# A change to a kernel

A Trainium2 kernel in raw Bass. Each change is traced through the code before it is run; then its result is given, and at the end why.

## The kernel

This version passes the check below. Parts that the changes do not touch are left out, as marked.

~~~python
from contextlib import ExitStack
import concourse.bass as bass
from concourse import mybir
ALU = mybir.AluOpType
ACT = mybir.ActivationFunctionType
F32 = mybir.dt.float32
BF16 = mybir.dt.bfloat16
AX_X = mybir.AxisListType.X
P = 128
BANK = 512
class Stage:
    def __init__(self, sem):
        self.sem, self.n = sem, 0
    def mark(self, ins, by=1):
        ins.then_inc(self.sem, by)
        self.n += by
        return self.n
def build(nc, x, ctxT, in_projT, ssm_par, x_projT, dt_projT, gate0T, up0T, down0T,
          gate1T, sh_upT, sh_down, grp1, ident_in, sel3_in, tri_in, sel64_in, steps_in, out):
    NL = 2
    B, L = 4, 256
    TOK = B * L
    TT = TOK // P
    C = x.shape[1]
    KC = C // P
    DI = in_projT.shape[2]
    ND = DI // P
    NS = 16
    DR = dt_projT.shape[1]
    HALF = TOK // 2
    E0 = up0T.shape[0]
    H0 = down0T.shape[1] * down0T.shape[2]
    HP = down0T.shape[1]
    HK = down0T.shape[2]
    TOPK0 = 4
    E1 = gate1T.shape[2]
    NG = grp1.shape[0]
    TOPK1 = 6
    CAP = 128
    EPS = 1e-5
    RING = 2
    STEPS = 2 * NS
    NB = (TOPK0 * TOK + E0 * (P - 1)) // P
    WR = 3
    BODY = 6
    BSTEP = 4
    with ExitStack() as ctx:
        def sb(name, shape, dt=F32):
            return ctx.enter_context(nc.sbuf_tensor(name, shape, dt))
        def sem(name):
            return ctx.enter_context(nc.semaphore(name))
        ps = ctx.enter_context(nc.psum_tensor("ps", [P, 8, BANK], F32))
# ... lines 53 to 58 left out
        inp = sb("inp", [P, NL, DI])
        par = sb("par", [P, NL, ND, 8])
        alog = sb("alog", [P, NL, ND, NS])
        xpr = sb("xpr", [P, NL, ND, P])
        dtp_w = sb("dtp_w", [DR, NL, DI])
        gate0 = sb("gate0", [P, KC, E0])
        gate1 = sb("gate1", [P, KC, E1])
        shu = sb("shu", [P, KC, P])
        shd = sb("shd", [P // 2, C])
        u, delta, du = sb("u", [P, ND, TOK]), sb("delta", [P, ND, TOK]), sb("du", [P, ND, TOK])
        bc3 = sb("bc3", [P, TOK], BF16)
        negA = sb("negA", [P, NL, ND, NS])
        diagD = sb("diagD", [P, ND, P])
        dtlo = sb("dtlo", [DR, TOK])
        t0 = sb("t0", [P, ND, TOK])
        t1 = sb("t1", [P, ND, TOK])
        dA = sb("dA", [P, RING, ND, HALF])
        dBu = sb("dBu", [P, RING, ND, HALF])
        hs = sb("hs", [P, RING, ND, HALF])
# ... lines 78 to 86 left out
        xnT = sb("xnT", [P, KC, TOK])
# ... lines 88 to 92 left out
        rsum = sb("rsum", [P, TT])
        need = sb("need", [P, TT])
        first1 = sb("first1", [P, TT, E1])
        first0 = sb("first0", [P, TT, E0])
        maskb = sb("maskb", [P, TT, E1], BF16)
        w2x = dBu[:, 0, :, :].rearrange("p d (j a e) -> p (d j) a e", a=2, e=E1)
        wp12 = sb("wp12", [P, TOK], BF16)
        wp3 = sb("wp3", [P, TOK], BF16)
        wtmp, wmid = y1[:, 0, :], y1[0:E1, 1, :].bitcast(BF16)[:, 0:TOK]
        ug0 = sb("ug0", [P, WR, KC, 2 * H0])
        dn0 = sb("dn0", [HP, WR, HK, C])
        th, pg, hx, hT = (sb(n, [P, RING, BANK]) for n in ("th", "pg", "hx", "hT"))
        xd_sb = sb("xd_sb", [P, 3, C])
        xdT = sb("xdT", [P, RING, KC, P])
        ysb = sb("ysb", [P, RING, C])
        steps = sb("steps", [P, 96])
        slot_f = sb("slot_f", [P, TOPK0, TT])
        slot_u = sb("slot_u", [P, TOPK0, TT], mybir.dt.uint32)
        wk = sb("wk", [P, TOPK0, TT])
        nblk = sb("nblk", [P, E0])
# ... lines 113 to 116 left out
        I32 = mybir.dt.int32
        blk_need = sb("blk_need", [1, 64], I32)
        blk_ring = sb("blk_ring", [1, 64], I32)
        end_i = sb("end_i", [1, E0], I32)
        zero = ysb[:, 0, :]
        gb = delta[:, :, :].rearrange("p d (r c) -> p (d r) c", c=C)
        xd = nc.dram_tensor("xd", ((NB + 1) * P, C), F32, kind="Internal").ap()
        yd = nc.dram_tensor("yd", (NB * P, C), F32, kind="Internal").ap()
        GR = 4
        g1w = ug0[:, :, :, :].rearrange("p w k n -> p (w k n)")[:, 0:GR * grp1.shape[2]].rearrange("p (g n) -> p g n", g=GR)
        s_in = [sem(f"s_in{i}") for i in range(6)]
        s_w = [sem(f"s_w{i}") for i in range(WR)]
        s_xd = [sem(f"s_xd{i}") for i in range(3)]
        s_y = [sem(f"s_y{i}") for i in range(RING)]
        s_gb = [sem(f"s_gb{i}") for i in range(8)]
        s_zero, s_scat = sem("s_zero"), sem("s_scat")
        s_g1 = [sem(f"s_g1{i}") for i in range(GR)]
        s_store = sem("s_store")
        pe_s, act_s, dve_s, pool_s = Stage(sem("pe_s")), Stage(sem("act_s")), Stage(sem("dve_s")), Stage(sem("pool_s"))
        b_ready, c_ready = sem("b_ready"), sem("c_ready")
        da_ready, csb_ready = sem("da_ready"), sem("csb_ready")
        dbu_done, scan_done = sem("dbu_done"), sem("scan_done")
        hc_done, y_done = sem("hc_done"), sem("y_done")
        bc_ps, bc_sb = sem("bc_ps"), sem("bc_sb")
        w_loaded = sem("w_loaded")
        x_turned, xdT_ready = sem("x_turned"), sem("xdT_ready")
        up_done, th_done, p_done, h_done = sem("up_done"), sem("th_done"), sem("p_done"), sem("h_done")
        h_turned, hT_ready, dn_done, y_evac = sem("h_turned"), sem("hT_ready"), sem("dn_done"), sem("y_evac")
        da1, dbu1, scan1, hc1, add1 = (sem(n) for n in ("da1", "dbu1", "scan1", "hc1", "add1"))
        s_comb = sem("s_comb")
        g_g, g_v, g_w, g_th, g_p, g_q, g_h, g_dn = (sem(f"g_{n}") for n in
            ("g", "v", "w", "th", "p", "q", "h", "dn"))
        block = ctx.enter_context(nc.Block())
        x_t = x.rearrange("(j p) c -> p j c", p=P)
        out_t = out.rearrange("(j p) c -> p j c", p=P)
        def places(*names):
            return {n: i + 1 for i, n in enumerate(" ".join(names).split())}
        PE = places("xin0 xdbl0 dtp0 y_init0 y_init1 y_all0 yT0 xnT0 logit0 xin1 pos0 xdbl1 dtp1",
                    "yT1 xnT1 logit1 pos1 wT1 sh_up0 sh_up1 sh_dn0 sh_dn1 ffn1")
        AC = places("negA th_u0 dtlo0 abs0 e0 ln0 zth0 ex0 th_u1 dtlo1 abs1 e1 ln1 y1init",
                    "zth1 ex1 sh_th0 sh_th1")
        DVE = places("zero conv0 u0 bc0 v0 w0 delta0 du0 consts zstat0 zh0 G0 yz0 xnew0 nstat0 xn0 xnT0",
                     "lsub0 sel0 slots0 blocks0 route0 conv1 u1 bc1 v1 w1 delta1 du1 combined",
                     "zstat1 zh1 G1 yz1 xnew1 nstat1 xn1 xnT1 lsub1 sel1 route1 wparts1 sh_h0 sh_h1 out")
        POOL = places("zero zr0 nr0 y1 zr1 nr1")
        def has(i, c):
            return not isinstance(i, int) or 0 <= BODY * i + c < NB
        def nth(i, c):
            return i * BODY + c
        def per(i, c, ring):
            return i * (BODY // ring) + c // ring
        BODIES = 2 * NS // BSTEP
        def bodies(eng, body):
            for h in range(2):
                first = h * BODIES // 2
                last = first + BODIES // 2 - h
                with eng.Fori(first, last) as i:
                    body(i, h, (i - first) * BSTEP)
                if h == 1:
                    body(BODIES - 1, h, NS - BSTEP)
        @block.sync
        def _(sp):
            sp.dma_start(ctx_sb[:, :], ctxT).then_inc(s_in[0], 16)
            sp.dma_start(inp[:, :, :], in_projT.rearrange("k p d -> p k d")).then_inc(s_in[0], 16)
            sp.dma_start(par[:, :, :, :], ssm_par[:, :, :, 0:8]).then_inc(s_in[0], 16)
            sp.dma_start(alog[:, :, :, :], ssm_par[:, :, :, 8:8 + NS]).then_inc(s_in[1], 16)
            sp.dma_start(xpr[:, :, :, :], x_projT).then_inc(s_in[1], 16)
            sp.dma_start(dtp_w[:, :, :], dt_projT.rearrange("k r d -> r k d")).then_inc(s_in[1], 16)
            sp.dma_start(ident[:, :], ident_in).then_inc(s_in[2], 16)
            sp.dma_start(sel3[:, :], sel3_in).then_inc(s_in[2], 16)
            sp.dma_start(xs[:, :, :], x_t).then_inc(s_in[3], 16)
            sp.dma_start(tri[:, :, :], tri_in).then_inc(s_in[4], 16)
            sp.dma_start(sel64[:, :], sel64_in).then_inc(s_in[4], 16)
            sp.dma_start(gate0[:, :, :], gate0T).then_inc(s_in[4], 16)
            sp.dma_start(gate1[:, :, :], gate1T).then_inc(s_in[4], 16)
            sp.dma_start(shu[:, :, :], sh_upT).then_inc(s_in[4], 16)
            sp.dma_start(shd[:, :], sh_down).then_inc(s_in[4], 16)
            sp.dma_start(steps[:, :], steps_in).then_inc(s_in[5], 16)
            sp.wait_ge(dve_s.sem, DVE["zero"])
            sp.dma_start(xd.rearrange("(b p) c -> p b c", p=P), zero[:, :].unsqueeze(1).to_broadcast([P, NB + 1, C])).then_inc(s_zero, 16)
            def load_expert(e, q):
                sp.dma_start(ug0[:, q, :, :], up0T[bass.ds(e, 1), :, :, :].rearrange("o p k n -> (o p) k n")).then_inc(s_w[q], 16)
                sp.dma_start(dn0[:, q, :, :], down0T[bass.ds(e, 1), :, :, :].rearrange("o p k n -> (o p) k n")).then_inc(s_w[q], 16)
            for q in range(WR):
                load_expert(q, q)
            for q in range(WR):
                sp.wait_ge(s_w[q], 32)
                sp.sem_inc(w_loaded, 1)
            sp.wait_ge(dve_s.sem, DVE["blocks0"])
            def next_expert(i, q):
                e = i * WR + q
                sp.wait_ge(dn_done, sp.value_load(end_i[0:1, bass.ds(e - WR, 1)], min_val=1, max_val=NB + 1))
                load_expert(e, q)
                sp.wait_ge(s_w[q], i * 32 + 32)
                sp.sem_inc(w_loaded, 1)
            with sp.Fori(1, E0 // WR) as i:
                for q in range(WR):
                    next_expert(i, q)
            for e in range(E0 // WR * WR, E0):
                next_expert(E0 // WR, e % WR)
            sp.wait_ge(dn_done, NB + 1)
            for q in range(GR):
                sp.dma_start(g1w[:, q, :], grp1[q]).then_inc(s_g1[q], 16)
            with sp.Fori(1, NG // GR) as i:
                for q in range(GR):
                    sp.wait_ge(g_dn, (i * GR + q - GR + 1) * 2)
                    sp.dma_start(g1w[:, q, :], grp1[bass.ds(i * GR + q, 1), :, :].rearrange("o p n -> (o p) n")).then_inc(s_g1[q], 16)
            sp.wait_ge(dve_s.sem, DVE["out"])
            sp.dma_start(out_t, xs[:, :, :]).then_inc(s_store, 16)
            sp.wait_ge(s_store, 16)
        @block.tensor
        def _(pe):
            def mark(ins, name):
                assert PE[name] == pe_s.n + 1, name
                pe_s.mark(ins)
            def project_in(k):
                for d in range(ND):
                    for h in range(2):
                        ins = pe.matmul(ps[:, 2 * d + h, :], inp[:, k, d * P:(d + 1) * P],
                                        ctx_sb[:, h * HALF:(h + 1) * HALF], start=True, stop=True)
                mark(ins, f"xin{k}")
            def prep(k):
                pe.wait_ge(dve_s.sem, DVE[f"u{k}"])
                for h in range(2):
                    for d in range(ND):
                        ins = pe.matmul(ps[:, 4 + h, :], xpr[:, k, d, :], u[:, d, h * HALF:(h + 1) * HALF],
                                        start=(d == 0), stop=(d == ND - 1))
                mark(ins, f"xdbl{k}")
                pe.wait_ge(act_s.sem, AC[f"dtlo{k}"])
                for d in range(ND):
                    for h in range(2):
# ... lines 248 to 250 left out
            def rep(h, n, q, S):
                rhs = bc3[:, h * HALF:(h + 1) * HALF]
                pe.wait_ge(dbu_done, S + 1)
                pe.matmul(ps[:, 4 + q, :], sel3[:, bass.ds(n, 1)].to_broadcast([P, P]), rhs,
                          start=True, stop=True).then_inc(b_ready, 1)
                pe.wait_ge(csb_ready, S + 1)
                pe.matmul(ps[:, 6 + q, :], sel3[:, bass.ds(n + NS, 1)].to_broadcast([P, P]), rhs,
                          start=True, stop=True).then_inc(c_ready, 1)
            def ysum(h, q, S):
                pe.wait_ge(hc_done, S + RING + 1)
                for d in range(ND):
                    ins = pe.matmul(ps[:, 2 * h + d, :], ident[:, :], hC[:, q, d, :],
                                    start=False, stop=True, skip_group_check=True)
                ins.then_inc(y_done, 1)
            def mixer0():
                for h in range(2):
                    base = h * NS
                    if h == 0:
                        pe.wait_ge(dve_s.sem, DVE["consts"])
                    for d in range(ND):
                        ins = pe.matmul(ps[:, 2 * h + d, :], diagD[:, d, :],
# ... lines 272 to 297 left out
            def logits(k, gate, E):
                pe.wait_ge(dve_s.sem, DVE[f"xnT{k}"])
                pe.wait_ge(s_in[4], 6 * 16)
                for j in range(TT):
                    for c in range(KC):
                        ins = pe.matmul(ps[:, 4, j * E:(j + 1) * E], xnT[:, c, j * P:(j + 1) * P], gate[:, c, :],
                                        start=(c == 0), stop=(c == KC - 1))
                mark(ins, f"logit{k}")
            def table(t, i, c, high):
                return pe.value_load(t[0:1, bass.ds(nth(i, c), 1)], min_val=0, max_val=high)
            ug_flat = ug0[:, :, :, :].rearrange("p w k n -> p (w k n)")
            dn_flat = dn0[:, :, :, :].rearrange("p w k n -> p (w k n)")
            def expert_of(i, c):
                if not has(i, c):
                    return None
                return table(blk_need, i, c, E0), table(blk_ring, i, c, WR - 1)
            def up(i, c, held, w):
                if c >= RING or not isinstance(i, int):
                    pe.wait_ge(h_done, nth(i, c) - RING + 1)
                pe.wait_ge(xdT_ready, nth(i, c) + 1)
                pe.wait_ge(w_loaded, held)
                for part in range(2):
                    for kc in range(KC):
                        ins = pe.matmul(ps[:, 2 * part + c % 2, 0:H0], xdT[:, c % 2, kc, :],
                                        ug_flat[:, bass.ds(w * (KC * 2 * H0) + (kc * 2 + part) * H0, H0)],
                                        start=(kc == 0), stop=(kc == KC - 1))
                ins.then_inc(up_done, 1)
            def turn_x(i, c):
                if not has(i, c):
                    return
                pe.wait_ge(s_xd[c % 3], per(i, c, 3) * 16 + 16)
                if c >= 1 or not isinstance(i, int):
                    pe.wait_ge(xdT_ready, nth(i, c))
                for kc in range(KC):
                    ins = pe.transpose(ps[:, 6, kc * P:(kc + 1) * P], xd_sb[:, c % 3, kc * P:(kc + 1) * P], ident[:, :])
                ins.then_inc(x_turned, 1)
            def turn_h(i, c):
                if not has(i, c):
                    return
                pe.wait_ge(h_done, nth(i, c) + 1)
                if c >= 1 or not isinstance(i, int):
                    pe.wait_ge(hT_ready, nth(i, c))
                for m in range(HK):
                    ins = pe.transpose(ps[0:HP, 4, m * P:(m + 1) * P], hx[:, c % 2, m * HP:(m + 1) * HP], ident[:, :])
                ins.then_inc(h_turned, 1)
            def down(i, c, w):
                pe.wait_ge(hT_ready, nth(i, c) + 1)
                pe.wait_ge(y_evac, nth(i, c) + 1)
                for m in range(HK):
                    ins = pe.matmul(ps[:, 5, 0:C], hT[0:HP, c % 2, m * P:(m + 1) * P],
                                    dn_flat[:, bass.ds(w * (HK * C) + m * C, C)],
                                    start=(m == 0), stop=(m == HK - 1))
                ins.then_inc(dn_done, 1)
            def rep1(i, h, n, item):
                m, is_c = item // 2, item % 2
                pe.wait_ge(bc_sb, i * (2 * BSTEP) + item + 1)
                pe.matmul(ps[:, 7, :], sel3[:, bass.ds(n + m + NS * is_c, 1)].to_broadcast([P, P]),
                          bc3[:, h * HALF:(h + 1) * HALF], start=True, stop=True).then_inc(bc_ps, 1)
            def body(i, h, n):
                items = list(range(2 * BSTEP))
# ... lines 358 to 374 left out
            def ffn0():
                pe.wait_ge(dve_s.sem, DVE["du1"])
                pe.sem_inc(dn_done, 1)
                turn_x(0, 0)
                up(0, 0, *expert_of(0, 0))
                turn_x(0, 1)
                up(0, 1, *expert_of(0, 1))
                turn_x(0, 2)
                turn_h(0, 0)
                bodies(pe, body)
            def shared1():
                for h in range(2):
                    if h == 1:
                        pe.wait_ge(dve_s.sem, DVE["sh_h0"])
                    for c in range(KC):
                        ins = pe.matmul(ps[:, 4, :], shu[:, c, :], xnT[:, c, h * HALF:(h + 1) * HALF],
                                        start=(c == 0), stop=(c == KC - 1))
                    mark(ins, f"sh_up{h}")
                for h in range(2):
                    pe.wait_ge(dve_s.sem, DVE[f"sh_h{h}"])
                    for t in range(4):
                        j = 4 * h + t
                        ins = pe.matmul(ps[:, j // 2, (j % 2) * C:(j % 2 + 1) * C], hT[0:P // 2, h, t * P:(t + 1) * P],
                                        shd[:, :], start=(j % 2 == 0), stop=True, skip_group_check=True)
                    mark(ins, f"sh_dn{h}")
            def up1(q, h, g, n):
                if n is not None:
                    pe.wait_ge(g_p, n)
                for part, done in ((0, g_g), (1, g_v)):
                    if part == 1 and n is not None:
                        pe.wait_ge(g_q, n)
                    for c in range(KC):
                        ins = pe.matmul(ps[:, 4 + part, :], g1w[:, q, (2 * c + part) * P:(2 * c + part + 1) * P],
                                        xnT[:, c, h * HALF:(h + 1) * HALF], start=(c == 0), stop=(c == KC - 1))
                    ins.then_inc(done, 1)
                if n is not None:
                    pe.wait_ge(g_h, n)
                sel = sel64[:, bass.ds(g * P, P)]
                pe.matmul(ps[:, 6, :], sel,
                          wp12[:, h * HALF:(h + 1) * HALF], start=True, stop=False)
                pe.matmul(ps[:, 6, :], sel,
                          wp3[:, h * HALF:(h + 1) * HALF], start=False, stop=True).then_inc(g_w, 1)
            def down1(q, h, n):
                pe.wait_ge(g_h, n + 1)
                for t in range(4):
                    j = 4 * h + t
                    ins = pe.matmul(ps[:, j // 2, (j % 2) * C:(j % 2 + 1) * C], hT[:, h, t * P:(t + 1) * P],
                                    g1w[:, q, 4 * P:4 * P + C], start=False, stop=True, skip_group_check=True)
                ins.then_inc(g_dn, 1)
            def ffn1():
                pe.wait_ge(dve_s.sem, DVE["wparts1"])
                def group(i, q):
                    pe.wait_ge(s_g1[q], i * 16 + 16)
                    for h in range(2):
                        n = (i * GR + q) * 2 + h
                        up1(q, h, i * GR + q, n + 1)
                        if not isinstance(n, int) or n > 0:
                            down1((q + h - 1) % GR, 1 - h, n)
                for q in range(GR):
                    group(0, q)
                with pe.Fori(1, NG // GR) as i:
                    for q in range(GR):
                        group(i, q)
                down1(GR - 1, 1, 2 * NG)
                pe.wait_ge(g_dn, 2 * NG)
                mark(pe.matmul(ps[0:1, 4, 0:1], ident[:, 0:1], ident[:, 0:1], start=True, stop=True), "ffn1")
            def earlier(k, E):
                pe.wait_ge(dve_s.sem, DVE[f"sel{k}"])
                mk = maskb[:, :, :].rearrange("p j e -> p (j e)")
                for j in range(TT):
                    for i in range(j + 1):
                        ins = pe.matmul(ps[:, 5, j * E:(j + 1) * E], tri[:, 0 if i == j else 1, :], mk[:, i * E:(i + 1) * E],
                                        start=(i == 0), stop=(i == j))
                if k == 0:
                    for i in range(TT):
                        ins = pe.matmul(ps[:, 5, TT * E:(TT + 1) * E], tri[:, 1, :], mk[:, i * E:(i + 1) * E],
                                        start=(i == 0), stop=(i == TT - 1))
                mark(ins, f"pos{k}")
# ... lines 453 to 466 left out
            earlier(1, E1)
            pe.wait_ge(dve_s.sem, DVE["route1"])
            for j in range(TT):
                ins = pe.transpose(ps[:, 6 + j // 4, (j % 4) * P:(j % 4 + 1) * P],
# ... lines 471 to 475 left out
        def _(act):
            def mark(ins, name):
                assert AC[name] == act_s.n + 1, name
                act_s.mark(ins)
# ... lines 480 to 492 left out
            def mixer0():
                for h in range(2):
                    base = h * NS
                    with act.Fori(0, NS // RING) as j:
                        for q in range(RING):
                            n = j * RING + q
                            S = n + base
                            act.wait_ge(scan_done, S + 1)
                            decay(0, h, n, q).then_inc(da_ready, 1)
                            act.wait_ge(c_ready, S + 1)
                            act.wait_ge(hc_done, S + 1)
                            act.activation(Csb[:, q, :], ps[:, 6 + q, :], ACT.Copy).then_inc(csb_ready, 1)
            def decay(k, h, n, q):
                for d in range(ND):
                    ins = act.activation(
                        dA[:, q, d, :].rearrange("p (b l) -> p b l", b=2)[:, :, 1:L],
                        delta[:, d, h * HALF:(h + 1) * HALF].rearrange("p (b l) -> p b l", b=2)[:, :, 1:L],
                        ACT.Exp, scale=negA[:, k, d, bass.ds(n, 1)])
                return ins
            def gate_in(k):
                act.wait_ge(dve_s.sem, DVE[f"zh{k}"])
                mark(act.activation(t1[:, :, :], t0[:, :, :], ACT.Tanh), f"zth{k}")
# ... lines 515 to 523 left out
            def route_exp(k, E):
                act.wait_ge(dve_s.sem, DVE[f"lsub{k}"])
                n = TT * E
                mark(act.activation(r0[:, :, :].rearrange("p j e -> p (j e)")[:, 0:n],
                                    r1[:, :, :].rearrange("p j e -> p (j e)")[:, 0:n], ACT.Exp), f"ex{k}")
            route_exp(0, E0)
            def load_rows(i, c):
                if has(i, c):
                    act.dma_start(xd_sb[:, c % 3, :], xd[bass.ds(nth(i, c) * P, P), :]).then_inc(s_xd[c % 3], 16)
            def gate(i, c):
                if not has(i, c):
                    return
                act.wait_ge(up_done, nth(i, c) + 1)
                if c >= RING or not isinstance(i, int):
                    act.wait_ge(p_done, nth(i, c) - RING + 1)
                act.activation(th[:, c % 2, 0:H0], ps[:, 2 + c % 2, 0:H0], ACT.Tanh, scale=0.5).then_inc(th_done, 1)
            def take_xT(i, c):
                if not has(i, c):
                    return
                act.wait_ge(x_turned, nth(i, c) + 1)
                if c >= RING or not isinstance(i, int):
                    act.wait_ge(up_done, nth(i, c) - RING + 1)
                act.activation(xdT[:, c % 2, :, :].rearrange("p k t -> p (k t)"), ps[:, 6, 0:C], ACT.Copy).then_inc(xdT_ready, 1)
                load_rows(i, c + 3)
            def take_hT(i, c):
                if not has(i, c):
                    return
                act.wait_ge(h_turned, nth(i, c) + 1)
                if c >= 1 or not isinstance(i, int):
                    act.wait_ge(dn_done, nth(i, c))
                act.activation(hT[0:HP, c % 2, :], ps[0:HP, 4, :], ACT.Copy).then_inc(hT_ready, 1)
            def take_y(i, c):
                if not has(i, c):
                    return
                act.wait_ge(dn_done, nth(i, c) + 2)
                act.wait_ge(s_y[c % 2], per(i, c, 2) * 16 + 16)
                act.activation(ysb[:, c % 2, :], ps[:, 5, 0:C], ACT.Copy).then_inc(y_evac, 1)
                act.wait_ge(y_evac, nth(i, c) + 2)
                act.dma_start(yd[bass.ds(nth(i, c) * P, P), :], ysb[:, c % 2, :]).then_inc(s_y[c % 2], 16)
            def take_bc(i, item):
                m, is_c = item // 2, item % 2
                t = i * BSTEP + m
                act.wait_ge(bc_ps, i * (2 * BSTEP) + item + 1)
                if is_c:
                    act.wait_ge(hc1, t + 1)
                else:
                    act.wait_ge(dbu1, t + 1)
                act.activation((Csb if is_c else Bsb)[:, m % 2, :], ps[:, 7, :], ACT.Copy).then_inc(bc_sb, 1)
            def decay1(i, h, n, m):
                act.wait_ge(scan1, i * BSTEP + m + 1)
                decay(1, h, n + m, m % 2).then_inc(da1, 1)
# ... lines 575 to 588 left out
            prep(1)
            act.wait_ge(dve_s.sem, DVE["du1"])
            for d in range(ND):
                ins = act.activation(y1[:, d, :], u[:, d, :], ACT.Copy, scale=par[:, 1, d, 6:7])
# ... lines 593 to 601 left out
            gate(0, 0)
            take_xT(0, 1)
            gate(0, 1)
            take_xT(0, 2)
            take_hT(0, 0)
            bodies(act, body)
            for q in range(RING):
                act.wait_ge(s_y[q], ((NB + 1 - q) // 2) * 16 + 16)
            act.sem_inc(y_evac, 1)
            gate_in(1)
            route_exp(1, E1)
            for h in range(2):
                act.wait_ge(pe_s.sem, PE[f"sh_up{h}"])
                mark(act.activation(th[P // 2:P, h, :], ps[P // 2:P, 4, :], ACT.Tanh, scale=0.5), f"sh_th{h}")
            with act.Fori(0, NG) as i:
                for h in range(2):
                    n = i * 2 + h
                    act.wait_ge(g_g, n + 1)
                    act.wait_ge(g_p, n + 1)
                    act.activation(th[:, h, :], ps[:, 4, :], ACT.Tanh, scale=0.5).then_inc(g_th, 1)
        @block.gpsimd
        def _(pool):
            for q in range(RING):
                for d in range(ND):
                    ins = pool.memset(dA[:, q, d, :].rearrange("p (b l) -> p b l", b=2)[:, :, 0:1], 0.0)
            pool.memset(expo[:, :], -0.5)
            pool.memset(first0[:, :, :], 1.0)
            pool.memset(first1[:, :, :], 1.0).then_inc(pool_s.sem, 1)
            pool.sem_inc(hc_done, RING)
            def rstd_of(k, pre):
                pool.wait_ge(dve_s.sem, DVE[f"{pre}stat{k}"])
                pool.tensor_tensor(rstd[:, :], mv[:, :, 1], expo[:, :], ALU.pow).then_inc(pool_s.sem, 1)
            def times_c(q):
                return pool.tensor_tensor(hC[:, q, :, :], hs[:, q, :, :],
                                          Csb[:, q, :].unsqueeze(1).to_broadcast([P, ND, HALF]), ALU.mult)
            rstd_of(0, "z")
            with pool.Fori(0, STEPS // RING) as i:
                for q in range(RING):
                    S = i * RING + q
                    pool.wait_ge(scan_done, S + RING + 1)
                    pool.wait_ge(csb_ready, S + RING + 1)
                    pool.wait_ge(y_done, S + 1)
                    times_c(q).then_inc(hc_done, 1)
            rstd_of(0, "n")
            pool.wait_ge(dve_s.sem, DVE["slots0"])
            pool.wait_ge(s_zero, 16)
            for j in range(TT):
                for k in range(TOPK0):
                    pool.indirect_dma_start(xd, bass.IndirectOffsetOnAxis(ap=slot_u[:, k, j:j + 1], axis=0),
                                            xn_rows[:, j, :], None).then_inc(s_scat, 16)
            pool.sem_inc(hc1, RING)
            pool.wait_ge(act_s.sem, AC["y1init"])
            pool.wait_ge(s_scat, TOPK0 * TT * 16)
            for h in range(2):
                with pool.Fori(0, NS // RING) as i:
                    for q in range(RING):
                        t = i * RING + q + h * NS
                        pool.wait_ge(scan1, t + RING + 1)
                        pool.wait_ge(bc_sb, t * 2 + 3)
                        times_c(q).then_inc(hc1, 1)
                        pool.wait_ge(hc1, t + RING + 1)
                        y = y1[:, :, h * HALF:(h + 1) * HALF]
                        pool.tensor_tensor(y, y, hC[:, q, :, :], ALU.add).then_inc(add1, 1)
                        pool.wait_ge(add1, t + 1)
            pool.sem_inc(pool_s.sem, 1)
            pool.wait_ge(y_evac, NB + 2)
            for q in range(RING):
                pool.wait_ge(s_y[q], ((NB + 1 - q) // 2) * 16 + 16)
            for j in range(TT):
                for k in range(TOPK0):
                    g = j * TOPK0 + k
                    if g >= 8:
                        pool.wait_ge(s_comb, g - 7)
                    pool.indirect_dma_start(gb[:, g % 8, :], None, yd,
                                            bass.IndirectOffsetOnAxis(ap=slot_u[:, k, j:j + 1], axis=0)).then_inc(s_gb[g % 8], 16)
            rstd_of(1, "z")
            rstd_of(1, "n")
        @block.vector
        def _(dve):
            dch = Stage(sem("dch"))
            def link(ins):
                dch.mark(ins)
                dve.wait_ge(dch.sem, dch.n)
            def mark(ins, name, wait=False):
                assert DVE[name] == dve_s.n + 1, name
                dve_s.mark(ins)
                if wait:
                    dve.wait_ge(dve_s.sem, dve_s.n)
            def prep(k):
                dve.wait_ge(pe_s.sem, PE[f"xin{k}"])
# ... lines 692 to 700 left out
                mark(ins, f"conv{k}")
                dve.wait_ge(act_s.sem, AC[f"th_u{k}"])
                mark(dve.scalar_tensor_tensor(u[:, :, :].rearrange("p a b -> p (a b)"), t0[:, :, :].rearrange("p a b -> p (a b)"), 1.0,
                                              u[:, :, :].rearrange("p a b -> p (a b)"), ALU.add, ALU.mult), f"u{k}", True)
# ... lines 705 to 707 left out
                r = t0[:, 0, :].rearrange("p (h t) -> p h t", h=2)
                dve.wait_ge(act_s.sem, AC[f"dtlo{k}"])
                link(dve.tensor_copy(p3, x2))
                link(dve.tensor_tensor(r[64:P], x2[64:P], p3[64:P], ALU.subtract))
# ... lines 712 to 717 left out
                mark(ins, f"v{k}")
                dve.wait_ge(act_s.sem, AC[f"e{k}"])
                e2 = t0[:, :, :].rearrange("p a b -> p (a b)")
                w2 = du[:, :, :].rearrange("p a b -> p (a b)")
# ... lines 722 to 724 left out
                mark(dve.scalar_tensor_tensor(w2, w2, 1.0, e2, ALU.subtract, ALU.subtract), f"w{k}", True)
                dve.wait_ge(act_s.sem, AC[f"ln{k}"])
                link(dve.tensor_tensor(l2, l2, w2, ALU.subtract))
                mark(dve.scalar_tensor_tensor(d2, d2, 0.0, l2, ALU.max, ALU.add), f"delta{k}", True)
# ... lines 729 to 742 left out
            def drive(h, q, row):
                return dve.tensor_tensor(dBu[:, q, :, :], du[:, :, h * HALF:(h + 1) * HALF],
                                         row.unsqueeze(1).to_broadcast([P, ND, HALF]), ALU.mult)
            def scan(q):
                return dve.tensor_tensor_scan(hs[:, q, :, :].rearrange("p a b -> p (a b)"),
                                              dA[:, q, :, :].rearrange("p a b -> p (a b)"),
                                              dBu[:, q, :, :].rearrange("p a b -> p (a b)"), 0.0, ALU.mult, ALU.add)
            def mixer0():
                for h in range(2):
                    base = h * NS
                    with dve.Fori(0, NS // RING) as j:
                        for q in range(RING):
                            S = j * RING + q + base
                            dve.wait_ge(b_ready, S + 1)
                            drive(h, q, ps[:, 4 + q, :]).then_inc(dbu_done, 1)
                            dve.wait_ge(da_ready, S + 1)
                            dve.wait_ge(dbu_done, S + RING + 1)
                            dve.wait_ge(hc_done, S + 1)
                            scan(q).then_inc(scan_done, 1)
            def norm_stats(name):
                for j in range(TT):
                    ins = dve.bn_stats(stats[:, j, :], xs[:, j, :])
                link(ins)
                for j in range(TT):
                    ins = dve.bn_aggr(mv[:, j, :], stats[:, j, :])
                link(ins)
                mark(dve.tensor_scalar(mv[:, :, 1], mv[:, :, 1], EPS, None, ALU.add), name)
            def gate_in(k):
                if k == 0:
                    dve.wait_ge(s_in[3], 16)
                norm_stats(f"zstat{k}")
                dve.wait_ge(pool_s.sem, POOL[f"zr{k}"])
                link(dve.tensor_scalar(rstd[:, :], rstd[:, :], 0.5, None, ALU.mult))
                for j in range(TT):
                    ins = dve.tensor_scalar(t0[:, j % 2, (j // 2) * L:(j // 2 + 1) * L], xs[:, j, :], mv[:, j, 0:1],
                                            rstd[:, j:j + 1], ALU.subtract, ALU.mult)
                mark(ins, f"zh{k}", True)
                dve.wait_ge(act_s.sem, AC[f"zth{k}"])
                z = t0[:, :, :].rearrange("p a b -> p (a b)")
                g = t1[:, :, :].rearrange("p a b -> p (a b)")
                mark(dve.scalar_tensor_tensor(g, g, 1.0, z, ALU.add, ALU.mult), f"G{k}", True)
            def mixer_out(k):
                if k == 0:
                    dve.wait_ge(pe_s.sem, PE["y_all0"])
                else:
                    dve.wait_ge(pool_s.sem, POOL["y1"])
                for h in range(2):
                    t = slice(h * HALF, (h + 1) * HALF)
                    y = ps[:, 2 * h:2 * h + 2, :] if k == 0 else y1[:, :, t]
                    ins = dve.tensor_tensor(t0[:, :, t], y, t1[:, :, t], ALU.mult)
                mark(ins, f"yz{k}")
            def norm_out(k):
                dve.wait_ge(pe_s.sem, PE[f"yT{k}"])
                xf = xs[:, :, :].rearrange("p j c -> p (j c)")
                mark(dve.tensor_tensor(xf, xf, ps[:, 4:8, :].rearrange("p h t -> p (h t)"), ALU.add), f"xnew{k}", True)
                norm_stats(f"nstat{k}")
                dve.wait_ge(pool_s.sem, POOL[f"nr{k}"])
                tf = xn_rows[:, :, :].rearrange("p j c -> p (j c)")
                for j in range(TT):
                    ins = dve.tensor_scalar(tf[:, j * C:(j + 1) * C], xs[:, j, :], mv[:, j, 0:1],
                                            rstd[:, j:j + 1], ALU.subtract, ALU.mult)
                mark(ins, f"xn{k}")
                dve.wait_ge(pe_s.sem, PE[f"xnT{k}"])
                mark(dve.tensor_copy(xnT[:, :, :].rearrange("p c t -> p (c t)"), ps[:, 0:4, :].rearrange("p h t -> p (h t)")), f"xnT{k}")
            def by_e(t, E):
                return t[:, :, :].rearrange("p j e -> p (j e)")[:, 0:TT * E].rearrange("p (j e) -> p j e", e=E)
            def flat(t, E):
                return t[:, :, :].rearrange("p j e -> p (j e)")[:, 0:TT * E]
# ... lines 811 to 834 left out
            NE = TT * E0
# ... lines 836 to 840 left out
            def over_k(t):
                return t.unsqueeze(1).to_broadcast([P, TOPK0, NE])
# ... lines 843 to 860 left out
            NBP = NB + 1
# ... lines 862 to 871 left out
            NM = (E0 - 1) // WR
# ... lines 873 to 888 left out
            def hidden(i, c):
                if not has(i, c):
                    return
                dve.wait_ge(th_done, nth(i, c) + 1)
                dve.scalar_tensor_tensor(pg[:, c % 2, 0:H0], th[:, c % 2, 0:H0], 1.0, ps[:, 2 + c % 2, 0:H0],
                                         ALU.add, ALU.mult).then_inc(p_done, 1)
                dve.wait_ge(p_done, nth(i, c) + 1)
                if c >= RING or not isinstance(i, int):
                    dve.wait_ge(h_turned, nth(i, c) - RING + 1)
                dve.scalar_tensor_tensor(hx[:, c % 2, 0:H0], pg[:, c % 2, 0:H0], 0.5, ps[:, c % 2, 0:H0],
                                         ALU.mult, ALU.mult).then_inc(h_done, 1)
            def body(i, h, n):
                for r in range(BODY):
                    if r < BSTEP:
                        t = i * BSTEP + r
                        dve.wait_ge(bc_sb, t * 2 + 2)
                        drive(h, r % 2, Bsb[:, r % 2, :]).then_inc(dbu1, 1)
                        dve.wait_ge(dbu1, t + RING + 1)
                        dve.wait_ge(da1, t + 1)
                        dve.wait_ge(hc1, t + 1)
                        scan(r % 2).then_inc(scan1, 1)
                    hidden(i, r + RING)
# ... lines 911 to 920 left out
                    ins = dve.scalar_tensor_tensor(xs[:, j, :], gb[:, g % 8, :], wk[:, k, j:j + 1], xs[:, j, :], ALU.mult, ALU.add)
                    ins.then_inc(s_comb, 1)
            dve.wait_ge(s_comb, TT * TOPK0)
            mark(dve.tensor_copy(need[:, :], need[:, :]), "combined", True)
            gate_in(1)
            mixer_out(1)
            norm_out(1)
            dve.wait_ge(pe_s.sem, PE["logit1"])
            mark(dve.tensor_scalar(r1[:, :, :], ps[:, 4, :].rearrange("p (j e) -> p j e", j=TT), -1.0, None, ALU.mult), "lsub1")
            dve.wait_ge(act_s.sem, AC["ex1"])
            link(dve.tensor_scalar(r0[:, :, :], r0[:, :, :], 1.0, None, ALU.add))
            link(dve.reciprocal(lg[:, :, :], r0[:, :, :]))
            pick(lg[:, :, :], E1, TOPK1)
            mark(dve.tensor_copy(maskb[:, :, :], r2[:, :, :]), "sel1")
            link(dve.tensor_tensor(r0[:, :, :], lg[:, :, :], r2[:, :, :], ALU.mult))
            link(dve.tensor_reduce(need[:, :], r0[:, :, :], AX_X, ALU.add))
            link(dve.reciprocal(need[:, :], need[:, :]))
            link(dve.tensor_tensor(r0[:, :, :], r0[:, :, :], need[:, :].unsqueeze(2).to_broadcast([P, TT, E1]), ALU.mult))
            dve.wait_ge(pe_s.sem, PE["pos1"])
# ... lines 940 to 950 left out
            mark(dve.tensor_tensor(wp3[0:E1, :], wtmp[0:E1, :], wmid[:, :], ALU.subtract), "wparts1", True)
            for h in range(2):
                dve.wait_ge(act_s.sem, AC[f"sh_th{h}"])
                link(dve.scalar_tensor_tensor(pg[P // 2:P, h, :], th[P // 2:P, h, :], 1.0, ps[P // 2:P, 4, :], ALU.add, ALU.mult))
                mark(dve.scalar_tensor_tensor(hT[0:P // 2, h, :], pg[P // 2:P, h, :], 0.5, ps[0:P // 2, 4, :], ALU.mult, ALU.mult), f"sh_h{h}", True)
# ... lines 956 to 958 left out
            with dve.Fori(0, NG) as i:
                for h in range(2):
                    n = i * 2 + h
                    dve.wait_ge(g_th, n + 1)
                    dve.scalar_tensor_tensor(pg[:, h, :], th[:, h, :], 1.0, ps[:, 4, :], ALU.add, ALU.mult).then_inc(g_p, 1)
                    dve.wait_ge(g_v, n + 1)
                    dve.wait_ge(g_p, n + 2)
                    dve.scalar_tensor_tensor(hx[:, h, :], pg[:, h, :], 0.5, ps[:, 5, :], ALU.mult, ALU.mult).then_inc(g_q, 1)
                    dve.wait_ge(g_w, n + 1)
                    dve.wait_ge(g_q, n + 2)
                    dve.tensor_tensor(hT[:, h, :], hx[:, h, :], ps[:, 6, :], ALU.mult).then_inc(g_h, 1)
            dve.wait_ge(pe_s.sem, PE["ffn1"])
            xf = xs[:, :, :].rearrange("p j c -> p (j c)")
            mark(dve.tensor_tensor(xf, xf, ps[:, 0:4, :].rearrange("p h t -> p (h t)"), ALU.add), "out")
def lay_out(inp):
    import numpy as np
    g = {k: np.asarray(v) for k, v in inp.items()}
    f = np.float32
    P = 128
    x = g["x"]
    B, L, C = x.shape
# ... lines 980 to 1000 left out
    up, gt, dn = g["L0_ffn_W_up"], g["L0_ffn_W_gate"], g["L0_ffn_W_down"]
    E, H, _ = up.shape
# ... lines 1003 to 1010 left out
    EG = P // H1
    NG = E1 // EG
# ... lines 1013 to 1033 left out
def kernel(**inputs):
# ... lines 1035 to 1039 left out
    for name, a in lay_out(inputs).items():
        a = np.ascontiguousarray(a)
        arrays[f"in_{name}"] = a
        args.append(nc.dram_tensor(f"in_{name}", a.shape, mybir.dt.from_np(a.dtype), kind="ExternalInput").ap())
    shape = inputs["x"].shape
    out = nc.dram_tensor("out_0", (shape[0] * shape[1], shape[2]), F32, kind="ExternalOutput").ap()
# ... lines 1046 to 1049 left out
~~~

## The check

Each version is built for the chip and then run in the instruction-level simulator with its race detector on. The run must end, and the outputs must be finite and agree with the reference within bounds. A version can fail by a data race, a semaphore race, a deadlock, NaN or inf, wrong values, a read of memory that it has not written, or a refusal by the build. The simulator fills memory that was never written with NaN and refuses most reads of bytes that still belong to an earlier tile.

## Change 1, to the kernel above

~~~diff
--- before.py
+++ after.py
@@ -4,6 +4,7 @@
 ALU = mybir.AluOpType
 ACT = mybir.ActivationFunctionType
 F32 = mybir.dt.float32
+F32R = mybir.dt.float32r
 BF16 = mybir.dt.bfloat16
 AX_X = mybir.AxisListType.X
 P = 128
@@ -65,7 +66,7 @@
         gate1 = sb("gate1", [P, KC, E1])
         shu = sb("shu", [P, KC, P])
         shd = sb("shd", [P // 2, C])
-        u, delta, du = sb("u", [P, ND, TOK]), sb("delta", [P, ND, TOK]), sb("du", [P, ND, TOK])
+        delta = sb("delta", [P, ND, TOK])
         bc3 = sb("bc3", [P, TOK], BF16)
         negA = sb("negA", [P, NL, ND, NS])
         diagD = sb("diagD", [P, ND, P])
@@ -99,8 +100,6 @@
         wp12 = sb("wp12", [P, TOK], BF16)
         wp3 = sb("wp3", [P, TOK], BF16)
         wtmp, wmid = y1[:, 0, :], y1[0:E1, 1, :].bitcast(BF16)[:, 0:TOK]
-        ug0 = sb("ug0", [P, WR, KC, 2 * H0])
-        dn0 = sb("dn0", [HP, WR, HK, C])
         th, pg, hx, hT = (sb(n, [P, RING, BANK]) for n in ("th", "pg", "hx", "hT"))
         xd_sb = sb("xd_sb", [P, 3, C])
         xdT = sb("xdT", [P, RING, KC, P])
@@ -123,7 +122,14 @@
         xd = nc.dram_tensor("xd", ((NB + 1) * P, C), F32, kind="Internal").ap()
         yd = nc.dram_tensor("yd", (NB * P, C), F32, kind="Internal").ap()
         GR = 4
-        g1w = ug0[:, :, :, :].rearrange("p w k n -> p (w k n)")[:, 0:GR * grp1.shape[2]].rearrange("p (g n) -> p g n", g=GR)
+        GN = grp1.shape[2]
+        with (nc.sbuf_tensor("ug0", [P, WR, KC, 2 * H0], F32) as ug0, nc.sbuf_tensor("dn0", [HP, WR, HK, C], F32) as dn0,
+              nc.sbuf_tensor("u", [P, ND, TOK], F32) as u, nc.sbuf_tensor("du", [P, ND, TOK], F32) as du):
+            pass
+        g1w = sb("g1w", [P, GR, GN])
+        w_hi, w_lo = sb("w_hi", [P, RING, GN], F32R), sb("w_lo", [P, RING, GN], F32R)
+        x_hi, x_lo = sb("x_hi", [P, KC, TOK], F32R), sb("x_lo", [P, KC, TOK], F32R)
+        h_hi, h_lo = sb("h_hi", [P, RING, BANK], F32R), sb("h_lo", [P, RING, BANK], F32R)
         s_in = [sem(f"s_in{i}") for i in range(6)]
         s_w = [sem(f"s_w{i}") for i in range(WR)]
         s_xd = [sem(f"s_xd{i}") for i in range(3)]
@@ -144,8 +150,8 @@
         h_turned, hT_ready, dn_done, y_evac = sem("h_turned"), sem("hT_ready"), sem("dn_done"), sem("y_evac")
         da1, dbu1, scan1, hc1, add1 = (sem(n) for n in ("da1", "dbu1", "scan1", "hc1", "add1"))
         s_comb = sem("s_comb")
-        g_g, g_v, g_w, g_th, g_p, g_q, g_h, g_dn = (sem(f"g_{n}") for n in
-            ("g", "v", "w", "th", "p", "q", "h", "dn"))
+        g_g, g_v, g_w, g_th, g_p, g_q, g_h, g_dn, g_hhi, g_hlo, g_whi, g_wlo = (sem(f"g_{n}") for n in
+            ("g", "v", "w", "th", "p", "q", "h", "dn", "hhi", "hlo", "whi", "wlo"))
         block = ctx.enter_context(nc.Block())
         x_t = x.rearrange("(j p) c -> p j c", p=P)
         out_t = out.rearrange("(j p) c -> p j c", p=P)
@@ -154,10 +160,10 @@
         PE = places("xin0 xdbl0 dtp0 y_init0 y_init1 y_all0 yT0 xnT0 logit0 xin1 pos0 xdbl1 dtp1",
                     "yT1 xnT1 logit1 pos1 wT1 sh_up0 sh_up1 sh_dn0 sh_dn1 ffn1")
         AC = places("negA th_u0 dtlo0 abs0 e0 ln0 zth0 ex0 th_u1 dtlo1 abs1 e1 ln1 y1init",
-                    "zth1 ex1 sh_th0 sh_th1")
+                    "zth1 xhi1 ex1 sh_th0 sh_th1")
         DVE = places("zero conv0 u0 bc0 v0 w0 delta0 du0 consts zstat0 zh0 G0 yz0 xnew0 nstat0 xn0 xnT0",
                      "lsub0 sel0 slots0 blocks0 route0 conv1 u1 bc1 v1 w1 delta1 du1 combined",
-                     "zstat1 zh1 G1 yz1 xnew1 nstat1 xn1 xnT1 lsub1 sel1 route1 wparts1 sh_h0 sh_h1 out")
+                     "zstat1 zh1 G1 yz1 xnew1 nstat1 xn1 xnT1 lsub1 xlo1 sel1 route1 wparts1 sh_h0 sh_h1 out")
         POOL = places("zero zr0 nr0 y1 zr1 nr1")
         def has(i, c):
             return not isinstance(i, int) or 0 <= BODY * i + c < NB
@@ -219,7 +225,7 @@
                 sp.dma_start(g1w[:, q, :], grp1[q]).then_inc(s_g1[q], 16)
             with sp.Fori(1, NG // GR) as i:
                 for q in range(GR):
-                    sp.wait_ge(g_dn, (i * GR + q - GR + 1) * 2)
+                    sp.wait_ge(g_wlo, i * GR + q - GR + 1)
                     sp.dma_start(g1w[:, q, :], grp1[bass.ds(i * GR + q, 1), :, :].rearrange("o p n -> (o p) n")).then_inc(s_g1[q], 16)
             sp.wait_ge(dve_s.sem, DVE["out"])
             sp.dma_start(out_t, xs[:, :, :]).then_inc(s_store, 16)
@@ -397,15 +403,21 @@
                         ins = pe.matmul(ps[:, j // 2, (j % 2) * C:(j % 2 + 1) * C], hT[0:P // 2, h, t * P:(t + 1) * P],
                                         shd[:, :], start=(j % 2 == 0), stop=True, skip_group_check=True)
                     mark(ins, f"sh_dn{h}")
+            def parts(dst, a_hi, a_lo, b_hi, b_lo, where, start):
+                for m, (at_a, at_b) in enumerate(where):
+                    for p, (a, b) in enumerate(((a_hi, b_hi), (a_hi, b_lo), (a_lo, b_hi))):
+                        ins = pe.matmul(dst, a[at_a], b[at_b], start=start and m + p == 0,
+                                        stop=m == len(where) - 1 and p == 2, skip_group_check=not start)
+                return ins
             def up1(q, h, g, n):
                 if n is not None:
                     pe.wait_ge(g_p, n)
                 for part, done in ((0, g_g), (1, g_v)):
                     if part == 1 and n is not None:
                         pe.wait_ge(g_q, n)
-                    for c in range(KC):
-                        ins = pe.matmul(ps[:, 4 + part, :], g1w[:, q, (2 * c + part) * P:(2 * c + part + 1) * P],
-                                        xnT[:, c, h * HALF:(h + 1) * HALF], start=(c == 0), stop=(c == KC - 1))
+                    ins = parts(ps[:, 4 + part, :], w_hi, w_lo, x_hi, x_lo,
+                                [((slice(None), q % RING, slice((2 * c + part) * P, (2 * c + part + 1) * P)),
+                                  (slice(None), c, slice(h * HALF, (h + 1) * HALF))) for c in range(KC)], True)
                     ins.then_inc(done, 1)
                 if n is not None:
                     pe.wait_ge(g_h, n)
@@ -415,16 +427,17 @@
                 pe.matmul(ps[:, 6, :], sel,
                           wp3[:, h * HALF:(h + 1) * HALF], start=False, stop=True).then_inc(g_w, 1)
             def down1(q, h, n):
-                pe.wait_ge(g_h, n + 1)
+                pe.wait_ge(g_hlo, n)
                 for t in range(4):
                     j = 4 * h + t
-                    ins = pe.matmul(ps[:, j // 2, (j % 2) * C:(j % 2 + 1) * C], hT[:, h, t * P:(t + 1) * P],
-                                    g1w[:, q, 4 * P:4 * P + C], start=False, stop=True, skip_group_check=True)
+                    ins = parts(ps[:, j // 2, (j % 2) * C:(j % 2 + 1) * C], h_hi, h_lo, w_hi, w_lo,
+                                [((slice(None), h, slice(t * P, (t + 1) * P)),
+                                  (slice(None), q % RING, slice(4 * P, 4 * P + C)))], False)
                 ins.then_inc(g_dn, 1)
             def ffn1():
                 pe.wait_ge(dve_s.sem, DVE["wparts1"])
                 def group(i, q):
-                    pe.wait_ge(s_g1[q], i * 16 + 16)
+                    pe.wait_ge(g_wlo, i * GR + q + 1)
                     for h in range(2):
                         n = (i * GR + q) * 2 + h
                         up1(q, h, i * GR + q, n + 1)
@@ -608,17 +621,43 @@
             for q in range(RING):
                 act.wait_ge(s_y[q], ((NB + 1 - q) // 2) * 16 + 16)
             act.sem_inc(y_evac, 1)
+            def weights_hi(i, q, free=None):
+                act.wait_ge(s_g1[q], i * 16 + 16)
+                if free is not None:
+                    act.wait_ge(g_dn, free)
+                act.activation(w_hi[:, q % RING, :], g1w[:, q, :], ACT.Copy).then_inc(g_whi, 1)
+            weights_hi(0, 0)
+            weights_hi(0, 1)
             gate_in(1)
+            act.wait_ge(dve_s.sem, DVE["xnT1"])
+            mark(act.activation(x_hi[:, :, :], xnT[:, :, :], ACT.Copy), "xhi1")
             route_exp(1, E1)
             for h in range(2):
                 act.wait_ge(pe_s.sem, PE[f"sh_up{h}"])
                 mark(act.activation(th[P // 2:P, h, :], ps[P // 2:P, 4, :], ACT.Tanh, scale=0.5), f"sh_th{h}")
-            with act.Fori(0, NG) as i:
+            def half_group(h, n):
+                act.wait_ge(g_g, n + 1)
+                act.wait_ge(g_p, n + 1)
+                act.activation(th[:, h, :], ps[:, 4, :], ACT.Tanh, scale=0.5).then_inc(g_th, 1)
+                act.wait_ge(g_h, n + 2)
+                if not isinstance(n, int) or n >= RING:
+                    act.wait_ge(g_dn, n - RING + 1)
+                act.activation(h_hi[:, h, :], hT[:, h, :], ACT.Copy).then_inc(g_hhi, 1)
+            def group(i, q):
                 for h in range(2):
-                    n = i * 2 + h
-                    act.wait_ge(g_g, n + 1)
-                    act.wait_ge(g_p, n + 1)
-                    act.activation(th[:, h, :], ps[:, 4, :], ACT.Tanh, scale=0.5).then_inc(g_th, 1)
+                    half_group(h, (i * GR + q) * 2 + h)
+                    if h == 0 and (not isinstance(i, int) or i or q):
+                        weights_hi(i + (q + 1) // GR, (q + 1) % GR, (i * GR + q) * 2)
+            for q in range(GR):
+                group(0, q)
+            with act.Fori(1, NG // GR - 1) as i:
+                for q in range(GR):
+                    group(i, q)
+            last = NG // GR - 1
+            for q in range(GR - 1):
+                group(last, q)
+            for h in range(2):
+                half_group(h, (NG - 1) * 2 + h)
         @block.gpsimd
         def _(pool):
             for q in range(RING):
@@ -676,6 +715,10 @@
                                             bass.IndirectOffsetOnAxis(ap=slot_u[:, k, j:j + 1], axis=0)).then_inc(s_gb[g % 8], 16)
             rstd_of(1, "z")
             rstd_of(1, "n")
+            with pool.Fori(0, NG // GR) as i:
+                for q in range(GR):
+                    pool.wait_ge(g_whi, i * GR + q + 1)
+                    pool.tensor_tensor(w_lo[:, q % RING, :], g1w[:, q, :], w_hi[:, q % RING, :].bitcast(F32), ALU.subtract).then_inc(g_wlo, 1)
         @block.vector
         def _(dve):
             dch = Stage(sem("dch"))
@@ -927,6 +970,8 @@
             norm_out(1)
             dve.wait_ge(pe_s.sem, PE["logit1"])
             mark(dve.tensor_scalar(r1[:, :, :], ps[:, 4, :].rearrange("p (j e) -> p j e", j=TT), -1.0, None, ALU.mult), "lsub1")
+            dve.wait_ge(act_s.sem, AC["xhi1"])
+            mark(dve.tensor_tensor(x_lo[:, :, :], xnT[:, :, :], x_hi[:, :, :].bitcast(F32), ALU.subtract), "xlo1")
             dve.wait_ge(act_s.sem, AC["ex1"])
             link(dve.tensor_scalar(r0[:, :, :], r0[:, :, :], 1.0, None, ALU.add))
             link(dve.reciprocal(lg[:, :, :], r0[:, :, :]))
@@ -967,6 +1012,8 @@
                     dve.wait_ge(g_w, n + 1)
                     dve.wait_ge(g_q, n + 2)
                     dve.tensor_tensor(hT[:, h, :], hx[:, h, :], ps[:, 6, :], ALU.mult).then_inc(g_h, 1)
+                    dve.wait_ge(g_hhi, n + 1)
+                    dve.tensor_tensor(h_lo[:, h, :], hT[:, h, :], h_hi[:, h, :].bitcast(F32), ALU.subtract).then_inc(g_hlo, 1)
             dve.wait_ge(pe_s.sem, PE["ffn1"])
             xf = xs[:, :, :].rearrange("p j c -> p (j c)")
             mark(dve.tensor_tensor(xf, xf, ps[:, 0:4, :].rearrange("p h t -> p (h t)"), ALU.add), "out")
~~~

### Trace

1. The diff, in order.
 - `F32R` is added. `u`, `du`, `ug0`, `dn0` leave their old places and are allocated in a `with ...: pass`, so their bytes are released. `g1w`, `w_hi`, `w_lo`, `x_hi`, `x_lo`, `h_hi`, `h_lo` are then allocated, presumably over them.
 - New semaphores are `g_hhi`, `g_hlo`, `g_whi`, `g_wlo`. New places are `xhi1` (AC) and `xlo1` (DVE).
 - SP: the `g1w` refill now waits on `g_wlo`, not `g_dn`.
 - PE: `parts` makes three products per matmul; `up1`, `down1` and `group` change operands and waits.
 - ACT: `weights_hi`, `x_hi`, `half_group`, and a loop with peeled first and last trips.
 - Pool: the `w_lo` loop. DVE: `x_lo` and `h_lo`.

2. Sizes. `ps[:, 4:8, :]` holds TT*C = 2048 columns with TT = 8, so C = 256 and KC = 2. `xf` of 2048 columns is added to the yT banks, and mixer banks `2*h+d` give ND = 2. `lsub1` gives E1 = 64. `down1` reads `4*P:4*P+C`, so GN is at least 768; 768 is taken. The new bytes per partition are 12288 (`g1w`), 2*6144 (`w_hi`, `w_lo`), 2*8192 (`x_hi`, `x_lo`) and 2*4096 (`h_hi`, `h_lo`), 49152 in all. Released are 48*H0 + 3072*HK + 16384. The old `g1w` view fitted in `ug0`, so H0 >= 256, and HP <= 128 gives HK >= 2. Growth is therefore at most 14336 bytes. Several allocations are in lines left out and H0 is not printed, so the total cannot be formed. This remains a risk.

3. Question: can an overlaid write meet live data? Take the old region's start as X.
 - `g1w` at X..X+12288 lies inside `ug0`. SP writes it after `sp.wait_ge(dn_done, NB + 1)`. `dn_done` gets 1 from `pe.sem_inc` and 1 per `down`, so NB+1 means every block's matmuls are complete; `up` matmuls precede theirs on PE, where the Trainium skill says matmuls complete in program order. Expert loads were each awaited through `s_w`.
 - `w_hi` at X+12288..X+18432 lies inside `ug0` plus `dn0`, at least 12288+6144 = 18432. ACT waits `s_g1[q]` first, which follows the same `dn_done`.
 - `w_lo` may reach `u`. Pool writes it after `rstd_of(1, "n")`, so after `nstat1`. Readers of `u` in layer 1 (PE `xdbl1`, ACT `y1init`, DVE) lie before that; Pool itself also waited for `y1init`.
 - `x_hi`, `x_lo`, `h_hi`, `h_lo` may reach `du`. Its last reader is `drive` in DVE's bodies, and DVE waits `dbu1` at t + RING + 1 before each scan. ACT writes `x_hi` after `xnT1`, later on DVE.
 The overlays close on those waits.

4. Are the new places in order? ACT runs `gate_in(1)` (`zth1`), then `xhi1`, then `route_exp` (`ex1`), which matches. DVE marks `lsub1`, `xlo1`, then `sel1`. Could the earlier ACT wait stall? It needs `xnT1`, which DVE reaches without `ex1`. DVE's `xhi1` wait follows `lsub1`, and ACT needs nothing from DVE between. PE's `wparts1` wait covers `x_lo`, and `x_hi` through DVE's wait. No cycle there.

5. Are `weights_hi(0, 0)` and `(0, 1)` before `gate_in(1)` harmful? They wait for SP's first four group loads, which wait only on `dn_done`. ACT has finished its bodies and already given the final `y_evac`, so PE and Pool are not held.

6. Weight slots, g = i*GR+q, slot g%2. ACT at group g, h = 0, calls `weights_hi` for g+1 with free = 2g.
 - g = 0: skipped, since group 1 is loaded beforehand. g = 1: loads group 2 once `g_dn` >= 2, halves 0 and 1, that is group 0, the slot's last user.
 - g = 7 (i = 1, q = 3): index i+1, q 0, group 8, `s_g1[0]` >= 48; `g_dn` >= 14 frees group 6.
 - Last: `range(GR - 1)` ends at group NG-2, which loads NG-1; the last two halves then run without a load. Every group is loaded once.
 Does Pool still read old `w_hi`? PE's `group` waited `g_wlo` >= g before using group g-1, and its downs produced `g_dn`, so Pool had finished. The same chain frees `w_lo`.

7. `g1w` refill: SP for group g waits `g_wlo >= g - 3`, meaning group g-4's `w_lo` is done. Pool waited for `g_whi`, so both readers of the slot are done. For g = 4 the threshold is 1, group 0. PE no longer reads `g1w`, so dropping `g_dn` leaves no reader unguarded.

8. Half-group slots. The existing `up1(n + 1)` thresholds imply initial increments on `g_p`, `g_q`, `g_h`, presumably in the lines left out before the DVE loop; DVE's own `g_p, n + 2` after half n agrees.
 - n = 0: ACT waits `g_h` >= 2, half 0's `hT`; `h_hi[0]` is written; DVE waits `g_hhi` >= 1 and writes `h_lo[0]`. PE calls `down1(..., 1)` and waits `g_hlo` >= 1, which starts from 0. Correct.
 - n = 10: `g_dn` >= 9 covers halves 0..8, and half 8 used slot 0. DVE's `h_lo` is behind that through `g_hhi`.
 - `hT[h]` rewrite at n = 10: DVE already waited `g_hhi` >= 9 in half 8, so ACT's read is finished; DVE's own read of half 8 is also behind `g_hlo`/`g_dn`, which ACT awaited for intervening `h_hi` writes by one half less.

9. That last item needs correcting: DVE's `h_lo` read of `hT` for half 8 must precede its rewrite in half 10. PE's `up1` for half 10 follows `down1` of half 8 in program order, and that waited `g_hlo` >= 9. DVE's rewrite waits `g_w` >= 11, produced by PE afterwards. The order therefore exists. For n = 0, the `g_w` wait also puts the write after PE's shared-expert reads of `hT`.

10. Does the tighter chain deadlock? At group g, ACT finishes half 2g's `h_hi`, then waits `g_dn` >= 2g. Half 2g-1's down comes after `up1(2g)`, which was already needed for the tanh; its other waits need half 2g-1's finished DVE work. `h_lo(2g-1)` needs an `h_hi` already issued. SP's load of g+1 needs `g_wlo` >= g-2, already given. PE's group g+1 then needs the Pool part. At half n, ACT's `g_dn` >= n-1 is given after `up1(n-1)`. It advances, the last trip included.

11. Operand rules and values. Pool reads and writes SBUF only; subtract inputs are viewed as F32. Both matmul operands are F32R, written by ACT, DVE or Pool into F32R buffers. Output stays in fp32 PSUM, N is 512 or 256. `start and m + p == 0` is true only on the first of six products; `down1` never starts, keeping the sum seeded by `sh_dn`. hi*hi + hi*lo + lo*hi drops only lo*lo, whether the rounding is coarse or absent. The Trainium skill does not say which roundings float32r applies. PE's bank 4 rewrite still waits on `g_p`, after ACT and DVE read it.

12. No fault appears in the printed code. The riskiest new access is reuse of weight slots, closed by `act.wait_ge(g_dn, free)` together with PE's `g_wlo` wait. The residual risk is the build: SBUF space and F32R acceptance. A pass is the forecast, with refusal by the build next.

Verdict before the run: it passes the check (chance of passing: 80 in 100).

### Result

The version passed the check.

## Why change 1 passed

A near version deadlocked:

~~~text
DeadlockException: Deadlock detected!
simulate(): machine quiescent with 34 timeline(s) still parked — deadlock:
  core 0 I-249: parked on SemWait { wait: SyncWait { sync_type: semaphore, id: 131, ant_name: Some("dve_s"), wait_mode: sem_ge_imm, wait_value: Some(46), wait_reg: None }, receive_overhead_ns: 0 }
  core 0 I-3177: parked on SemWait { wait: SyncWait { sync_type: semaphore, id: 169, ant_name: Some("g_hlo"), wait_mode: sem_ge_imm, wait_value: Some(33), wait_reg: None }, receive_overhead_ns: 29 }
[cut]
~~~

From that version to this one:

~~~diff
--- before.py
+++ after.py
@@ -428,5 +428,5 @@
                           wp3[:, h * HALF:(h + 1) * HALF], start=False, stop=True).then_inc(g_w, 1)
             def down1(q, h, n):
-                pe.wait_ge(g_hlo, n + 1)
+                pe.wait_ge(g_hlo, n)
                 for t in range(4):
                     j = 4 * h + t
~~~

The easiest place to break is the count in `down1`. Before the change it waited `g_h, n + 1`. The argument `n` equals the number of halves that must be done, because `group` calls `down1` for half n-1 with `n`. The extra 1 is consistent with a seed on `g_h`, which other lines imply: `up1` waits `g_h` at n+1 for half n, and ACT waits `g_h, n + 2` after half n. The seeding line is among those left out.

The new `g_hlo` shows one increment per half, in the DVE loop, and the passing threshold `pe.wait_ge(g_hlo, n)` needs no seed.

The near version kept `n + 1`. Inside the loop that only asks for half n as well. `up1` for it is already issued, and ACT's `g_dn` thresholds are still reached, so PE goes on. The last call, `down1(GR - 1, 1, 2 * NG)`, then asks for 2*NG + 1. The message has PE parked on `g_hlo` at 33, so NG is 16 and only 32 increments exist. `dve_s` 46 is `out`, the 46th place: SP waits for it, while DVE waits for `ffn1`, which PE never reaches.

The rule comes from the code and the message: a threshold must not exceed the increments that can arrive.

The trace in hindsight. The forecast was right. Step 8 decided it: for `down1(..., 1)` it let `g_hlo` start from 0, so that 1 means half 0 done; the `n + 1` of the near version would break exactly that count. Step 10 says the last trip advances but does not run the final call by hand: it waits for 2*NG = 32, which the 32 increments meet. Three details of the trace do not hold, and none changes the verdict. Step 5 says that the two early `weights_hi` calls wait for the first four group loads; they wait for `s_g1[0]` and `s_g1[1]`, the first two. The last clause of step 8 falls short, since ACT's `g_dn` wait before half 9's `h_hi` covers halves 0 to 7 only; step 9 corrects it. Step 11's "drops only lo*lo" is too strong for coarse rounding: the lo parts are stored in F32R buffers too, so whatever rounding cut from them would also be lost; the pass shows only that the values stayed within the bounds. The seeds on `g_p`, `g_q` and `g_h` in step 8 were inferred from thresholds, since those lines are left out. The SBUF total left open in step 2 and the operand acceptance left open in step 12 are settled for this build by the pass; chip behaviour is not run.

To carry over. When a wait moves from a seeded semaphore to a new one, recount its threshold from the new semaphore's own increments, and run the final call after the loop, where an extra 1 has no later increment to meet it.
